# A change to a kernel

A Trainium2 kernel in raw Bass. Each change is traced through the code before it is run; then its result is given, and at the end why.

## The inputs

From the reference program:

~~~python
kernel_name = 'mk_decoder_preln_d2_seqx_r8_45b320'
~~~

The reference program's inputs, by name, type and shape:

~~~text
x: float32 [1, 1024, 128]
ctx_768: float32 [1, 6404, 96]
mask_BxS_bf1: bool [1, 1024]
mask_BxS2_bf1: bool [1, 6404]
L0_attn_norm_w: float32 [128]
L0_attn_in_proj_w: float32 [512, 128]
L0_attn_conv_w: float32 [256, 4]
L0_attn_conv_b: float32 [256]
L0_attn_x_proj_w: float32 [40, 256]
L0_attn_dt_proj_w: float32 [256, 8]
L0_attn_dt_proj_b: float32 [256]
L0_attn_A_log: float32 [256, 16]
L0_attn_D: float32 [256]
L0_attn_out_proj_w: float32 [128, 256]
L0_xattn_Wq: float32 [128, 128]
L0_xattn_bq: float32 [128]
L0_xattn_Wk: float32 [96, 128]
L0_xattn_bk: float32 [128]
L0_xattn_Wv: float32 [96, 128]
L0_xattn_bv: float32 [128]
L0_ffn_gate_w: float32 [128, 8]
L0_ffn_gate_b: float32 [8]
L0_ffn_expert_w: float32 [8, 128, 128]
L0_ffn_expert_b: float32 [8, 128]
L1_attn_WQ: float32 [128, 128]
L1_attn_WK: float32 [128, 128]
L1_attn_WV: float32 [128, 128]
L1_xattn_Wq: float32 [128, 128]
L1_xattn_Wk: float32 [96, 128]
L1_xattn_Wv: float32 [96, 128]
L1_xattn_W_film_in: float32 [128, 256]
L1_xattn_b_film_in: float32 [256]
L1_xattn_W_film_out: float32 [128, 256]
L1_xattn_b_film_out: float32 [256]
L1_xattn_g_norm_in: float32 [128]
L1_xattn_b_norm_in: float32 [128]
L1_xattn_g_norm_out: float32 [128]
L1_xattn_b_norm_out: float32 [128]
L1_xattn_g_ffn: float32 [128]
L1_xattn_b_ffn: float32 [128]
L1_xattn_W1: float32 [128, 512]
L1_xattn_b1: float32 [512]
L1_xattn_W2: float32 [512, 128]
L1_xattn_b2: float32 [128]
L1_xattn_log_dt: float32 [128]
L1_xattn_A_re: float32 [128, 64]
L1_xattn_A_im: float32 [128, 64]
L1_xattn_C_re: float32 [128, 64]
L1_xattn_C_im: float32 [128, 64]
L1_xattn_D_skip: float32 [128]
L1_xattn_mod_gate: float32 []
L1_ffn_ln1_w: float32 [128]
L1_ffn_ln2_w: float32 [128]
L1_ffn_Wq: float32 [128, 128]
L1_ffn_bq: float32 [128]
L1_ffn_Wk: float32 [128, 32]
L1_ffn_bk: float32 [32]
L1_ffn_Wv: float32 [128, 32]
L1_ffn_bv: float32 [32]
L1_ffn_qn_w: float32 [8]
L1_ffn_kn_w: float32 [8]
L1_ffn_Wg: float32 [8, 8]
L1_ffn_bg: float32 [8]
L1_ffn_Wo: float32 [128, 128]
L1_ffn_bo: float32 [128]
L1_ffn_Wr: float32 [128, 8]
L1_ffn_br: float32 [8]
L1_ffn_W1: float32 [8, 128, 512]
L1_ffn_b1: float32 [8, 512]
L1_ffn_W2: float32 [8, 256, 128]
L1_ffn_b2: float32 [8, 128]
~~~

## The kernel

This version passes the check below. Parts that the changes do not touch are left out, as marked.

~~~python
import itertools
from contextlib import ExitStack
import numpy as np
import concourse.bass as bass
from concourse import mybir
ALU = mybir.AluOpType
ACT = mybir.ActivationFunctionType
# ... lines 8 to 13 stand in the diff
D = 128
NT = S // P
S2 = 6404
DC = 96
HALF = 512
LN_EPS = 1e-5
# ... lines 20 to 24 left out
class Memory:
# ... lines 26 to 28 left out
    def sb(self, name, shape, dt=F32):
        return self.ctx.enter_context(self.nc.sbuf_tensor(f"{self.name}_{name}", shape, dt))
    def sem(self, name):
        handle = self.nc.alloc_semaphore(f"{self.name}_{name}")
        self.used.append(handle)
        return handle
def chained(eng, sem):
    count = [0]
    def link(ins):
        count[0] += 1
        ins.then_inc(sem, 1)
        eng.wait_ge(sem, count[0])
# ... lines 41 to 44 left out
def normalise(dve, link, x, stats, mv, rstd, var_ready, root_ready, xn, ready, second_eps=None,
              second=None):
# ... lines 47 to 75 left out
def mamba(nc, g, t, m):
    DI, NS, DR = 2 * D, 16, D // 16
    NC = DI // P
    TAPS = 4
    ps = g["psum"]
# ... lines 81 to 101 left out
    hT = m.sb("hT", [P, S + TAPS - 1])
# ... lines 103 to 111 left out
    rest = m.sb("rest", [BC3, S])
    hi = m.sb("hi", [BC3, S], BF16)
# ... lines 114 to 124 left out
    h_ready, xn_ready, hT_psum, hT_ready, raw_done, tap_done, z_done, xi_copied, z_ready, conv_done, xi_ready = (
        m.sem(n) for n in ("h_ready", "xn_ready", "hT_psum", "hT_ready", "raw_done", "tap_done", "z_done",
                           "xi_copied", "z_ready", "conv_done", "xi_ready"))
    taps_ready, bc_done, dt_copied, bc_read, split_ready, dt_done, abs_ready, relu_ready = (
        m.sem(n) for n in ("taps_ready", "bc_done", "dt_copied", "bc_read", "split_ready", "dt_done", "abs_ready",
                           "relu_ready"))
    soft_ready, delta_ready, du_ready, x_added = (
        m.sem(n) for n in ("soft_ready", "delta_ready", "du_ready", "x_added"))
    b_bcast, c_bcast, b_copied, decay_ready, drive_ready, scanned, read_ready, summed = (
        m.sem(n) for n in ("b_bcast", "c_bcast", "b_copied", "decay_ready", "drive_ready",
                           "scanned", "read_ready", "summed"))
# ... lines 136 to 285 left out
            transpose_tiles(pe, h, g["ident"][:], ps, h_ready, hT_psum)
# ... lines 287 to 436 left out
    k["rows"] = m.sb("s4d_rows", [P, HALF])
    k["ident"] = g["ident"]
    k["sem"] = {n: m.sem(f"s4d_{n}") for n in (
        "loaded", "dt_ready", "parts_ready", "small_ready", "small_done", "j_ready", "j_done",
        "left_ready", "i_ready", "sin_done", "grown", "decayed", "powers", "zeroed", "k_rows", "rows_copied",
        "k_psum", "k_ready")}
# ... lines 443 to 445 left out
    loaded = k["sem"]["loaded"]
# ... lines 447 to 453 left out
    sem = k["sem"]
# ... lines 455 to 471 left out
    link(dve.scalar_tensor_tensor(out=k["grow"][:], in0=k["tanh"][:], scalar=2.0, in1=k["tmp"][:],
                                  op0=ALU.mult, op1=ALU.mult))
    cos_b, sin_b, sin_half = k["angle"][:, 0, :], k["angle"][:, 1, :], k["angle"][:, 2, :]
    tt(k["er"][:], k["grow"][:], cos_b, ALU.mult)
    link(dve.scalar_tensor_tensor(out=k["tmp"][:], in0=sin_half, scalar=-2.0, in1=sin_half,
                                  op0=ALU.mult, op1=ALU.mult))
    tt(k["er"][:], k["er"][:], k["tmp"][:], ALU.add)
    link(dve.scalar_tensor_tensor(out=k["ei"][:], in0=k["grow"][:], scalar=1.0, in1=sin_b,
                                  op0=ALU.add, op1=ALU.mult))
# ... lines 481 to 544 left out
    sem = k["sem"]
# ... lines 546 to 555 left out
    sem = k["sem"]
# ... lines 557 to 579 left out
    sem = k["sem"]
# ... lines 581 to 583 left out
    act.activation(k["rows"][:], bank, ACT.Copy).then_inc(sem["rows_copied"], 1)
def s4d_copy_kernel(act, k, bank, r):
    sem = k["sem"]
# ... lines 587 to 590 left out
    sem = k["sem"]
# ... lines 592 to 600 left out
        last = pe.matmul(bank[32 * (c % 4):32 * (c % 4) + NT, slot * P:(slot + 1) * P], k["left"][:, d, :],
                         k["i_angle"][:, q % RING_Q, c, :], start=True, stop=True,
                         tile_position=(0, 32 * (c % 4)))
    last.then_inc(sem["k_rows"], 1)
def s4d_turn(pe, k, bank, r):
    sem = k["sem"]
# ... lines 607 to 610 left out
        last = pe.transpose(bank[:, slot * P:(slot + 1) * P], k["rows"][:, slot * P:(slot + 1) * P],
                            k["ident"][:])
    last.then_inc(sem["k_psum"], 1)
KT = -(-S2 // P)
K_LAST = S2 - (KT - 1) * P
# ... lines 616 to 628 left out
            "rest": m.sb("film_rest", [P, KEY_RESTS, CHUNK]),
            "hi": m.sb("film_hi", [P, KEY_PARTS, CHUNK], BF16),
            "mid": m.sb("film_mid", [P, KEY_PARTS, CHUNK], BF16),
            "low": m.sb("film_low", [P, KEY_PARTS, CHUNK], BF16),
            "stored": [m.sem(f"film_stored_{r}") for r in range(KEY_PARTS)],
            "sem": {n: m.sem(f"film_{n}") for n in sems}}
# ... lines 635 to 637 left out
                 ).then_inc(f["sem"]["mask_loaded"], 16)
def film_key_store(sp, g, f):
    sem = f["sem"]
# ... lines 641 to 655 left out
    sem = f["sem"]
# ... lines 657 to 660 left out
        pe.wait_ge(sem["rest_ready"], u)
    for b in range(0, w, HALF):
        cols = min(HALF, w - b)
        last = pe.matmul(banks[:, b // HALF, 0:cols], f["w"][:], ctx_T[0:DC, c + b:c + b + cols],
                         start=True, stop=True)
    last.then_inc(sem["psum"], 1)
def film_key_scalar(act, f, wide):
    sem = f["sem"]
    def middle(u):
        w = UNITS[u][1]
        act.wait_ge(sem["rest_ready"], u + 1)
# ... lines 672 to 675 left out
        act.wait_ge(sem["psum"], u + 1)
        film_key_slot(act, f, u)
        act.activation(f["hi"][:, u % KEY_PARTS, 0:w], wide[:, 0:w], ACT.Copy).then_inc(sem["hi_ready"], 1)
        middle(u)
def film_key_vector(dve, f, wide, u):
    sem = f["sem"]
# ... lines 682 to 685 left out
    dve.tensor_tensor(f["rest"][:, u % KEY_RESTS, 0:w], wide[:, 0:w], f["hi"][:, u % KEY_PARTS, 0:w],
                      ALU.subtract).then_inc(sem["rest_ready"], 1)
def film_key_pool(pool, f):
    sem = f["sem"]
# ... lines 690 to 711 left out
NH, DH = 4, 32
def cross_attention(nc, g, t, m):
    CA = DC + 1
    ps = g["psum"]
# ... lines 716 to 735 left out
    chain_dve, chain_pool = m.sem("chain_dve"), m.sem("chain_pool")
    var_ready, root_ready, xn_ready, xT_psum, xT_ready = (
        m.sem(n) for n in ("var_ready", "root_ready", "xn_ready", "xT_psum", "xT_ready"))
    q_done, q_ready, qc_done, qc_ready, score_done, max_read, top_ready = (
        m.sem(n) for n in ("q_done", "q_ready", "qc_done", "qc_ready", "score_done", "max_read",
                           "top_ready"))
    shift_done, shift_ready, prob_psum, prob_ready, pv_done, sum_ready, out_done = (
        m.sem(n) for n in ("shift_done", "shift_ready", "prob_psum", "prob_ready", "pv_done",
                           "sum_ready", "out_done"))
# ... lines 745 to 755 left out
    def pair(n):
        return ps[:, n:n + 2, :].rearrange("p b n -> p (b n)")
# ... lines 758 to 807 left out
            transpose_tiles(pe, xn, g["ident"][:], ps, xn_ready, xT_psum)
# ... lines 809 to 906 left out
def threshold_experts(nc, g, t, m):
    NE = 8
    THRESHOLD = 0.1
    ps = g["psum"]
# ... lines 911 to 914 left out
    logits = m.sb("logits", [P, NT, NE])
# ... lines 916 to 921 left out
    kept = m.sb("kept", [P, NT, NE])
    best = m.sb("best", [P, NT])
# ... lines 924 to 929 left out
    kept_ready, kT_psum, kT_ready, bias_done = (
        m.sem(n) for n in ("kept_ready", "kT_psum", "kT_ready", "bias_done"))
    loaded, chain_dve = m.sem("loaded"), m.sem("chain_dve")
    var_ready, root_ready, xn_ready, xT_psum, xT_ready = (
        m.sem(n) for n in ("var_ready", "root_ready", "xn_ready", "xT_psum", "xT_ready"))
    gate_done, shifted, exp_ready, expert_done, scaled_ready = (
        m.sem(n) for n in ("gate_done", "shifted", "exp_ready", "expert_done", "scaled_ready"))
    first_added, mixed_ready, mixed_added, chain_pool = (
        m.sem(n) for n in ("first_added", "mixed_ready", "mixed_added", "chain_pool"))
    N_LOADS = 4
    def spread(v):
        return v.unsqueeze(2).to_broadcast([P, NT, NE])
# ... lines 942 to 996 left out
            transpose_tiles(pe, xn, g["ident"][:], ps, xn_ready, xT_psum)
# ... lines 998 to 1056 left out
def causal_attention(nc, g, t, m):
    SCALE = float(D) ** -0.5
    ps = g["psum"]
# ... lines 1060 to 1074 left out
    chain_dve = m.sem("chain_dve")
    var_ready, root_ready, xn_ready, xT_psum, xT_ready = (
        m.sem(n) for n in ("var_ready", "root_ready", "xn_ready", "xT_psum", "xT_ready"))
    q_done, k_done, v_done, q_ready, k_ready, v_ready = (
        m.sem(n) for n in ("q_done", "k_done", "v_done", "q_ready", "k_ready", "v_ready"))
    score_done, low_ready, exp_ready, pT_psum, pT_ready, out_done, added = (
        m.sem(n) for n in ("score_done", "low_ready", "exp_ready",
                           "pT_psum", "pT_ready", "out_done", "added"))
# ... lines 1083 to 1097 left out
            def finish(j):
                i = TILES[j]
                dve.wait_ge(exp_ready, j + 1)
                link(dve.reciprocal(share[:, i:i + 1], total[:, i:i + 1]))
                dve.wait_ge(out_done, j + 1)
                dve.scalar_tensor_tensor(out=g["x"][:, i, :], in0=ps[:, 6 + j % 2, 0:D],
                                         scalar=share[:, i:i + 1], in1=g["x"][:, i, :],
                                         op0=ALU.mult, op1=ALU.add).then_inc(added, 1)
# ... lines 1106 to 1122 left out
            transpose_tiles(pe, xn, g["ident"][:], ps, xn_ready, xT_psum)
# ... lines 1124 to 1148 left out
            def turn(j):
                n = TILES[j] + 1
                pe.wait_ge(exp_ready, j + 1)
                if j >= 1:
                    pe.wait_ge(pT_ready, j)
                for k in range(n):
                    last = pe.transpose(ps[:, 4 + k // 4, (k % 4) * P:(k % 4 + 1) * P],
                                        score[:, j % 2, k * P:(k + 1) * P], g["ident"][:])
                last.then_inc(pT_psum, 1)
# ... lines 1158 to 1210 left out
TOP = 32
# ... lines 1212 to 1219 left out
def film_context(nc, g, t, m):
    a = {"qa": m.sb("qa", [P, NH, S], BF16), "qb": m.sb("qb", [P, NH, S], BF16),
# ... lines 1222 to 1227 left out
         "q_rows": nc.dram_tensor("q_rows", (3, P, S), BF16).ap(), "other_tiles": m.sem("other_tiles"),
         "ffn_loaded": m.sem("ffn_loaded"),
         "w_vf_store": nc.dram_tensor("film_w_vf", (DC, 4 * D), F32).ap(),
         "kf_store": nc.dram_tensor("film_kf", (P, N_SLOT * 2 * D), F32).ap(),
         "u_store": nc.dram_tensor("film_u", (P, NT * D), F32).ap()}
# ... lines 1233 to 1592 left out
        def turn(n, part):
            if part == 0:
                pe.wait_ge(mean_ready, n + 1)
                if n >= 1:
                    pe.wait_ge(mT_ready, n)
            for b, r in tiles(PIECES[n % NCH][1])[2 * part:2 * part + 2]:
                last = pe.transpose(ps[0:r, 6, b:b + P], mean[:, n % MEANS, b:b + r], g["ident"][:])
            i, u = divmod(n, NCH)
            if part == 1 and u == NCH - 1 and i >= 1:
                last = pe.transpose(ps[0:DC, 6, 3 * P:4 * P], c_tok[:], g["ident"][:])
            if part == 1:
                last.then_inc(mT_psum, 1)
# ... lines 1605 to 1742 left out
NF = 2 * S
# ... lines 1744 to 1746 left out
N_SLOT, N_EVEN = len(SLOTS), 5
# ... lines 1748 to 2158 left out
def film_out_ffn(nc, g, t, m, a):
    HID = 4 * D
    NH_ = HID // P
    ps = g["psum"]
    w1, b1, w2, b2, g_ffn, b_ffn, gain, shift = (
        a["ffn"][n] for n in ("w1", "b1", "w2", "b2", "g_ffn", "b_ffn", "gain", "shift"))
    warm = m.sb("warm", [P, 1])
    xt = m.sb("xt", [P, NT, D])
    h = m.sb("h", [P, NT, D])
    hT = m.sb("hT", [P, S])
    act_T = m.sb("act_T", [P, NH_, S])
# ... lines 2170 to 2173 left out
    chain_dve, h_ready, hT_psum, hT_ready, u_done, act_ready, out_done, normed = (
# ... lines 2175 to 2179 left out
    def tiles(v):
        return v.unsqueeze(1).to_broadcast([P, NT, D])
    with nc.Block() as block:
        @block.vector
        def _(dve):
# ... lines 2185 to 2191 left out
            for n in range(2):
                rows = slice(4 * n, 4 * n + 4)
# ... lines 2194 to 2202 left out
        def _(act):
            root(act, norm[0]["rstd"], 1, var_ready[0], root_ready[0])
            act.activation(warm[:], b_ffn, ACT.Gelu)
            for n in range(2):
                act.wait_ge(hT_psum, 4 * (n + 1))
                act.activation(hT[:, n * HALF:(n + 1) * HALF], ps[:, n, :], ACT.Identity,
                               scale=g_ffn[:, 0:1], bias=b_ffn[:, 0:1]).then_inc(hT_ready, 1)
            for unit in range(2 * NH_):
                n, q = divmod(unit, NH_)
                act.wait_ge(u_done, unit + 1)
                act.activation(act_T[:, q, n * HALF:(n + 1) * HALF], u_bank(unit), ACT.Gelu,
                               bias=b1[:, q:q + 1]).then_inc(act_ready, 1)
            root(act, norm[1]["rstd"], 1, var_ready[1], root_ready[1])
        @block.tensor
        def _(pe):
            transpose_tiles(pe, h, g["ident"][:], ps, h_ready, hT_psum)
            for unit in range(2 * NH_):
                n, q = divmod(unit, NH_)
                if q == 0:
                    pe.wait_ge(hT_ready, n + 1)
                if unit >= U_BANKS:
                    pe.wait_ge(act_ready, unit - U_BANKS + 1)
                pe.matmul(u_bank(unit), w1[:, q * P:(q + 1) * P], hT[:, n * HALF:(n + 1) * HALF], start=True,
                          stop=True).then_inc(u_done, 1)
            for n in range(2):
                pe.wait_ge(act_ready, NH_ * (n + 1))
                for i in range(4 * n, 4 * n + 4):
                    for q in range(NH_):
                        last = pe.matmul(ps[:, 6 + n, (i % 4) * D:(i % 4 + 1) * D], act_T[:, q, i * P:(i + 1) * P],
                                         w2[:, q, :], start=q == 0, stop=q == NH_ - 1)
                last.then_inc(out_done, 1)
HQ, HKV, HD = 16, 4, 8
HQK = HQ + HKV
PARTS9 = 9 * HD
# ... lines 2237 to 2249 stand in the diff
        a["split"] = mm.sb("split", [P, NT, HQK, SPLIT], BF16)
        a["v"] = mm.sb("v", [P, NT, HKV, OUT])
        for name in ("ident", "above", "below"):
            a[name] = mm.sb(name, [P, P], BF16)
        with ExitStack() as inner:
            gqa_project(nc, g, t, Memory(nc, inner, "gqa_project"), a)
# ... lines 2256 to 2262 left out
def gqa_project(nc, g, t, m, a):
    ps = g["psum"]
    WQKV = (HQ + 2 * HKV) * HD
    w, bias = m.sb("w", [P, WQKV]), m.sb("bias", [P, WQKV])
    ln_w = m.sb("ln_w", [P, 1])
    cos, sin = m.sb("cos", [P, NT, HD // 2]), m.sb("sin", [P, NT, HD // 2])
    qn_w, kn_w = m.sb("qn_w", [P, HD]), m.sb("kn_w", [P, HD])
    stats, mv, rstd = m.sb("stats", [P, NT, 6]), m.sb("mv", [P, NT, 2]), m.sb("rstd", [P, NT, 2])
    h, hT = m.sb("h", [P, NT, D]), m.sb("hT", [P, S])
    qkv = m.sb("qkv", [P, NT, HQ + 2 * HKV, HD])
    turned = m.sb("turned", [P, NT, HQK, HD])
    half = m.sb("half", [P, 2, NT, HQK, HD // 2])
    square = m.sb("square", [P, NT * HQK, HD])
    scale = m.sb("scale", [P, NT * HQK])
    eps = m.sb("eps", [P, 1])
    part = m.sb("part", [P, 3, NT, HQK, HD], BF16)
    rest = m.sb("rest", [P, NT, HQK, HD])
    loaded, chain_dve, var_ready, root_ready, h_ready, hT_psum, hT_ready = (
        m.sem(n) for n in ("loaded", "chain_dve", "var_ready", "root_ready", "h_ready", "hT_psum", "hT_ready"))
    qkv_done, qkv_ready, turned_ready, square_ready, scale_ready, weighted, part_ready = (
        m.sem(n) for n in ("qkv_done", "qkv_ready", "turned_ready", "square_ready", "scale_ready", "weighted",
# ... lines 2284 to 2288 left out
    with nc.Block() as block:
        @block.sync
        def _(sp):
            for dst, src in ((w[:], t["L1_Wqkv"]), (bias[:], t["L1_bqkv"].to_broadcast([P, WQKV])),
                             (ln_w[:], t["L1_ffn_ln1_w"].unsqueeze(1)),
                             (cos[:], t["rope_cos"].rearrange("(i p) c -> p i c", p=P)),
                             (sin[:], t["rope_sin"].rearrange("(i p) c -> p i c", p=P)),
                             (qn_w[:], t["L1_ffn_qn_w"].unsqueeze(0).to_broadcast([P, HD])),
# ... lines 2297 to 2314 stand in the diff
                             t["L1_ffn_Wg"]).then_inc(a["prefetched"], 16)
        @block.vector
        def _(dve):
            link = chained(dve, chain_dve)
            link(dve.memset(eps[:], 1e-6))
            normalise(dve, link, g["x"], stats, mv, rstd, var_ready, root_ready, a["xn"], h_ready,
                      1e-6, h)
            HH = HD // 2
            dve.wait_ge(loaded, 16 * N_LOADS)
            for n in range(2):
                half_rows = slice(4 * n, 4 * n + 4)
                for b in range(2 * n, 2 * n + 2):
                    dve.wait_ge(qkv_done, 2 * (b + 1))
                    dve.tensor_tensor(qkv[:, 2 * b:2 * b + 2].rearrange("p i h c -> p i (h c)"),
                                      ps[:, 4 + b, 0:2 * WQKV].rearrange("p (i n) -> p i n", i=2),
                                      bias[:].unsqueeze(1).to_broadcast([P, 2, WQKV]), ALU.add).then_inc(qkv_ready, 1)
                dve.wait_ge(qkv_ready, 2 * (n + 1))
                x1 = qkv[:, half_rows, 0:HQK, 0:HH]
# ... lines 2333 to 2341 left out
                rows = turned[:, half_rows]
# ... lines 2343 to 2345 left out
            dve.reduce_sum(scale[:], square[:], AX).then_inc(square_ready, 1)
            dve.wait_ge(scale_ready, 1)
# ... lines 2348 to 2350 left out
            dve.tensor_copy(part[:, 0], turned[:]).then_inc(part_ready, 1)
            dve.wait_ge(part_ready, 1)
            link(dve.tensor_tensor(rest[:], turned[:], part[:, 0], ALU.subtract))
            dve.tensor_copy(part[:, 1], rest[:]).then_inc(part_ready, 1)
            dve.wait_ge(part_ready, 2)
            dve.tensor_tensor(part[:, 2], rest[:], part[:, 1], ALU.subtract).then_inc(part_ready, 1)
# ... lines 2357 to 2389 left out
        def _(act):
            root(act, rstd, 2, var_ready, root_ready)
            act.wait_ge(loaded, 16 * N_LOADS)
            for n in range(2):
                act.wait_ge(hT_psum, 4 * (n + 1))
                act.activation(hT[:, n * HALF:(n + 1) * HALF], ps[:, n, :], ACT.Copy,
                               scale=ln_w[:, 0:1]).then_inc(hT_ready, 1)
# ... lines 2397 to 2411 left out
def gqa_attend(nc, g, t, m, a):
    SCALE = float(HD) ** -0.5
    ps = g["psum"]
    split = a["split"]
    ident, above, below = a["ident"], a["above"], a["below"]
# ... lines 2417 to 2420 left out
    rest = m.sb("rest", [P, 2, NT])
    prob = m.sb("prob", [P, 2, NT, S])
    chain_dve = m.sem("chain_dve")
# ... lines 2424 to 2428 left out
    def pair(n, cols):
        return ps[:, n:n + 2, :].rearrange("p b n -> p (b n)")[:, 0:cols]
# ... lines 2431 to 2433 left out
    def pieces(h, k):
        def count(k):
            return -(-(S - k * P) // HALF)
        first = h * sum(map(count, range(NT))) + sum(map(count, range(k)))
# ... lines 2438 to 2445 left out
    with nc.Block() as block:
        @block.tensor
        def _(pe):
            def turn(head, rows, done, bank=turned_bank):
                for i in range(NT):
                    last = pe.transpose(bank[0:rows, i * P:(i + 1) * P], split[:, i, head, 0:rows],
                                        ident[:])
                last.then_inc(done, 1)
# ... lines 2454 to 2523 left out
        def _(dve):
# ... lines 2525 to 2527 left out
            for step in range(STEPS + 1):
                h, k = divmod(step - OUT_LAG - NT, NT)
                if k == 0 and 0 <= h < HQ:
                    dve.wait_ge(pv_done, h + 1)
                    rows = a["stack"][64 * (h % 2):64 * (h % 2) + 64, h // 2, :]
# ... lines 2533 to 2549 left out
        def _(act):
# ... lines 2551 to 2557 left out
            for step in range(STEPS):
# ... lines 2559 to 2566 left out
                if 0 <= h < HQ:
                    if h >= 2 and k == 0:
                        act.wait_ge(pv_done, h - 1)
                    for n, q, w in pieces(h, k):
                        act.wait_ge(prob_psum, n + 1)
                        act.activation(prob[:, h % 2, k, q:q + w], ps[:, 4 + n % 2, 0:w], ACT.Exp,
                                       scale=SCALE).then_inc(prob_ready, 1)
def gqa_output(nc, g, t, m, a):
# ... lines 2575 to 2577 left out
    chain_dve, oT_psum, oT_ready, gate_done, gate_ready, gT_ready, out_done = (
# ... lines 2579 to 2582 left out
    turned, o_ready = m.sem("turned"), m.sem("o_ready")
    with nc.Block() as block:
        @block.tensor
        def _(pe):
# ... lines 2587 to 2591 left out
            pe.wait_ge(o_ready, HQ)
            for i in range(NT):
                pe.transpose(ps[:, i // 4, (i % 4) * P:(i % 4 + 1) * P], o[:, i, :],
                             g["ident"][:]).then_inc(oT_psum, 1)
            pe.wait_ge(a["prefetched"], 16 * N_PREFETCH)
            for n in range(2):
                pe.wait_ge(oT_ready, n + 1)
                pe.matmul(ps[:, 2 + n, :], w_g[:], oT[:, n * HALF:(n + 1) * HALF], start=True,
                          stop=True).then_inc(gate_done, 1)
# ... lines 2601 to 2605 left out
        def _(act):
            for n in range(2):
                act.wait_ge(oT_psum, 4 * (n + 1))
                act.activation(oT[:, n * HALF:(n + 1) * HALF], ps[:, n, :], ACT.Copy).then_inc(oT_ready, 1)
            for n in range(2):
                act.wait_ge(gate_done, n + 1)
                act.activation(gate_T[:, n * HALF:(n + 1) * HALF], ps[:, 2 + n, :], ACT.Sigmoid,
                               bias=b_g[:, 0:1]).then_inc(gate_ready, 1)
        @block.vector
        def _(dve):
            link = chained(dve, chain_dve)
            for k in range(HQ // 2):
                dve.wait_ge(turned, k + 1)
# ... lines 2619 to 2627 left out
            dve.wait_ge(o_ready, HQ)
            dve.wait_ge(a["prefetched"], 16 * N_PREFETCH)
            link(dve.tensor_tensor(a["xn"][:], a["xn"][:], b_o[:].unsqueeze(1).to_broadcast([P, NT, D]), ALU.add))
            for n in range(2):
                cols = slice(n * HALF, (n + 1) * HALF)
                dve.wait_ge(oT_ready, n + 1)
                dve.wait_ge(gate_ready, n + 1)
                dve.tensor_tensor(gT[:, cols], oT[:, cols], gate_T[:, cols], ALU.mult).then_inc(gT_ready, 1)
            for n in range(2):
                rows = slice(4 * n, 4 * n + 4)
                dve.wait_ge(out_done, 4 * (n + 1))
                dve.tensor_tensor(a["xn"][:, rows, :], a["xn"][:, rows, :],
                                  ps[:, 6 + n, :].rearrange("p (i d) -> p i d", d=D), ALU.add)
# ... lines 2641 to 2669 stand in the diff
            link = chained(dve, chain_dve)
            for i in range(NT):
                last = dve.bn_stats(stats[:, i, :], x1[:, i, :])
            link(last)
            for i in range(NT):
                last = dve.bn_aggr(mv[:, i, :], stats[:, i, :])
            link(last)
            link(dve.tensor_tensor(scale[:], mv[:, :, 0], mv[:, :, 0], ALU.mult))
            dve.scalar_tensor_tensor(out=scale[:], in0=scale[:], scalar=1e-6, in1=mv[:, :, 1],
                                     op0=ALU.add, op1=ALU.add).then_inc(scale_sq, 1)
            dve.wait_ge(scale_ready, 1)
            link(dve.reciprocal(scale[:], scale[:]))
# ... lines 2682 to 2749 stand in the diff
            act.activation(scale[:], scale[:], ACT.Sqrt).then_inc(scale_ready, 1)
            for n in range(2):
# ... lines 2752 to 2822 stand in the diff
    k = np.array(SLOTS)[None, :, None] + NR * np.arange(P)[None, None, :]
    turns = 2.0 * np.pi * (np.arange(P)[:, None, None] * k % NF) / NF
    ahead = np.stack([np.cos(turns), np.sin(turns), -np.sin(turns)], 2).astype(np.float32)
# ... lines 2826 to 2832 stand in the diff
            "above_diagonal": above, "ident": np.eye(P, dtype=np.float32), "onehot3": onehot3}
def laid_out(a):
    w = {k: v for k, v in a.items() if k.startswith("L")}
    w["x"] = a["x"].reshape(S, D)
    w["ctx"] = a["ctx_768"].reshape(S2, DC)
# ... lines 2838 to 2852 left out
    w["text_mask"] = a["mask_BxS_bf1"].reshape(S).view(np.uint8)
    for n in ("A_re", "A_im", "C_re", "C_im"):
        w[f"s4d_{n.lower()}"] = np.tile(a[f"L1_xattn_{n}"].T, (2, 1))
    w["mod_gate"] = a["L1_xattn_mod_gate"].reshape(1, 1)
    w["L1_b1_T"] = a["L1_xattn_b1"].reshape(4, P).T
# ... lines 2858 to 2864 stand in the diff
def decoder(nc, t):
    g = {}
    with ExitStack() as whole:
        g["psum"] = whole.enter_context(nc.psum_tensor("psum", [P, 8, HALF], F32))
        g["x"] = whole.enter_context(nc.sbuf_tensor("residual", [P, NT, D], F32))
        g["ident"] = whole.enter_context(nc.sbuf_tensor("ident", [P, P], F32))
        g["ones"] = whole.enter_context(nc.sbuf_tensor("ones", [1, HALF], F32))
# ... lines 2872 to 2877 stand in the diff
        g["ctx_T"] = first.enter_context(nc.sbuf_tensor("ctx_T", [DC + 1, S2], F32))
        Memory.used.clear()
        for part in PARTS:
            with ExitStack() as ctx:
                part(nc, g, t, Memory(nc, ctx, part.__name__))
# ... lines 2883 to 2916 left out
~~~

## The check

Each version is built for the chip and then run in the instruction-level simulator with its race detector on. The run must end, and the outputs must be finite and agree with the reference within bounds. A version can fail by a data race, a semaphore race, a deadlock, NaN or inf, wrong values, a read of memory that it has not written, or a refusal by the build. The simulator fills memory that was never written with NaN and refuses most reads of bytes that still belong to an earlier tile.

## Change 1, to the kernel above

~~~diff
--- before.py
+++ after.py
@@ -8,6 +8,8 @@
 F32 = mybir.dt.float32
 BF16 = mybir.dt.bfloat16
 U8 = mybir.dt.uint8
+I32 = mybir.dt.int32
+U32 = mybir.dt.uint32
 AX = mybir.AxisListType.X
 P = 128
 S = 1024
@@ -2237,13 +2239,21 @@
 SPLIT = PARTS9 + 3
 OUT = HD + 1
 NE, EH = 8, 256
-N_PREFETCH = 11 + HQ
+N_PREFETCH = 10 + HQ
+NTE = NT + NE - 1
+ROW = 2 * D + 4
+W1_AT, W2_AT, B1_AT, B2_AT, EW = 0, 2 * EH, 2 * EH + 2 * D, 2 * EH + 2 * D + 4, 2 * EH + 3 * D + 4
+PLAN = {"before": (0, P), "steps": (P, P + NT), "upto": (P + NT, P + NT + NE * NE),
+        "slots": (P + NT + NE * NE, P + NT + NE * NE + NTE)}
 def gqa_experts(nc, g, t, m):
     a = {"xn": m.sb("xn", [P, NT, D]), "stack": m.sb("stack", [P, HQ // 2, HALF])}
     a["weights"] = {n: m.sb(n, s) for n, s in (
         ("w_g", [P, D]), ("b_g", [P, 1]), ("w_o", [P, D]), ("b_o", [P, D]),
-        ("ln_w", [P, 1]), ("w_r", [P, NE]), ("b_r", [P, NE]), ("order", [P, NE]),
-        ("w1", [P, NE, 2 * EH]), ("b1", [P, NE, 4]), ("w2", [P, NE, 2, D]), ("b2", [NE, D]))}
+        ("ln_w", [P, 1]), ("w_r", [P, NE]), ("b_r", [P, NE]), ("order", [P, NE]))}
+    a["plan"] = m.sb("plan", [P, PLAN["slots"][1]])
+    a["ids"] = m.sb("ids", [P, NT], I32)
+    a["blank"] = m.sb("blank", [P, ROW])
+    a["blank_loaded"] = m.sem("blank_loaded")
     a["zeroed"], a["prefetched"] = m.sem("zeroed"), m.sem("prefetched")
     with ExitStack() as ctx:
         mm = Memory(nc, ctx, "gqa")
@@ -2297,18 +2307,18 @@
                              (kn_w[:], t["L1_ffn_kn_w"].unsqueeze(0).to_broadcast([P, HD])),
                              (masks_f[:, 0, :], t["above_diagonal"]), (masks_f[:, 1, :], t["below_diagonal"])):
                 sp.dma_start(dst, src).then_inc(loaded, 16)
+            sp.dma_start(a["blank"][:], t["blank_rows"]).then_inc(a["blank_loaded"], 16)
             wt = a["weights"]
             for dst, src in ((wt["b_g"][:], t["L1_bg_rep"].rearrange("o d -> d o")), (wt["w_o"][:], t["L1_ffn_Wo"]),
                              (wt["b_o"][:], broadcast_row("L1_ffn_bo", t)),
                              (wt["ln_w"][:], t["L1_ffn_ln2_w"].unsqueeze(1)),
                              (wt["w_r"][:], t["L1_ffn_Wr"]), (wt["b_r"][:], t["L1_ffn_br"].unsqueeze(0).to_broadcast([P, NE])),
                              (wt["order"][:], t["order"]),
-                             (wt["w1"][:], t["L1_ffn_W1"].rearrange("e p n -> p e n")),
-                             (wt["w2"][:], t["L1_ffn_W2"].rearrange("e (q p) d -> p e q d", p=P)),
-                             (wt["b2"][:], t["L1_ffn_b2"])):
+                             (a["plan"][:], t["dispatch_plan"]), (a["ids"][:], t["token_ids"])):
                 sp.dma_start(dst, src).then_inc(a["prefetched"], 16)
-            sp.dma_start(wt["b1"][:], t["L1_eb1_T"].rearrange("(e q p) -> p e q", e=NE, p=P),
-                         allow_slow_non_contiguous=True).then_inc(a["prefetched"], 16)
+            sp.wait_ge(a["blank_loaded"], 16)
+            sp.dma_start(g["slots"].rearrange("(k p) c -> p k c", p=P),
+                         a["blank"][:].unsqueeze(1).to_broadcast([P, NTE, ROW])).then_inc(a["prefetched"], 16)
             sp.wait_ge(a["zeroed"], 1)
             for h in range(HQ):
                 sp.dma_start(wt["w_g"][h * HD:(h + 1) * HD, h * HD:(h + 1) * HD],
@@ -2641,29 +2651,45 @@
 def top_expert(nc, g, t, m, a):
     ps = g["psum"]
     x1 = a["xn"]
-    ln_w, w_r, b_r, w1, b1, w2, b2, order = (
-        a["weights"][n] for n in ("ln_w", "w_r", "b_r", "w1", "b1", "w2", "b2", "order"))
+    ln_w, w_r, b_r, order = (a["weights"][n] for n in ("ln_w", "w_r", "b_r", "order"))
+    plan = {n: a["plan"][:, lo:hi] for n, (lo, hi) in PLAN.items()}
+    upto = plan["upto"].rearrange("p (e n) -> p e n", n=NE)
+    weights = m.sb("weights", [P, NTE, EW])
     stats, mv = m.sb("stats", [P, NT, 6]), m.sb("mv", [P, NT, 2])
     scale = m.sb("scale", [P, NT])
-    h, hT = m.sb("h", [P, NT, D]), m.sb("hT", [P, S])
+    rows, slot_rows = m.sb("rows", [P, NT, ROW]), m.sb("slot_rows", [P, NTE, ROW])
+    h, rest = rows[:, :, 0:D], rows[:, :, D:2 * D]
+    hT = m.sb("hT", [P, S])
+    ones = m.sb("ones", [P, P])
     best = m.sb("best", [P, NT])
-    rank = m.sb("rank", [P, NT, NE])
-    own = m.sb("own", [P, NT, NE])
-    logits = m.sb("logits", [P, NT, NE])
-    sig = m.sb("sig", [P, 2, S])
-    act_T = m.sb("act_T", [P, 2, 2, S])
-    kept = m.sb("kept", [P, 2, NT, D])
-    own_T = m.sb("own_T", [NE, S])
-    oT_psum, oT_ready, bias_done, bias_read, result, stored = (
-        m.sem(n) for n in ("oT_psum", "oT_ready", "bias_done", "bias_read", "result", "stored"))
-    CHOOSE_AT, BIAS_AT = 0, 2
-    chain_dve, scale_sq, scale_ready, h_ready, hT_psum, hT_ready, logit_done = (
-        m.sem(n) for n in ("chain_dve", "scale_sq", "scale_ready", "h_ready",
-                           "hT_psum", "hT_ready", "logit_done"))
-    u_done, sig_ready, act_ready, y_done, y_read, added, sum_ready = (
-        m.sem(n) for n in ("u_done", "sig_ready", "act_ready", "y_done", "y_read", "added", "sum_ready"))
-    def pair(n):
-        return ps[:, 2 * n:2 * n + 2, :].rearrange("p b n -> p (b n)")
+    rank, logits = m.sb("rank", [P, NT, NE]), m.sb("logits", [P, NT, NE])
+    own = m.sb("own", [P, NT + 1, NE])
+    more, upto_tiles = m.sb("more", [P, NE, NT]), m.sb("upto_tiles", [P, NE, NE])
+    tiles, ends, starts = m.sb("tiles", [P, NE]), m.sb("ends", [P, NE]), m.sb("starts", [P, NE])
+    place, place_f, place_u = m.sb("place", [P, NT, NE]), m.sb("place_f", [P, NT]), m.sb("place_u", [P, NT], U32)
+    past, owner_f = m.sb("past", [P, NTE, NE - 1]), m.sb("owner_f", [P, NTE])
+    owner = m.sb("owner", [P, NTE], I32)
+    warm = m.sb("warm", [P, 1])
+    slot_T, sig, act_T = m.sb("slot_T", [P, NTE, P]), m.sb("sig", [P, NTE, 2, P]), m.sb("act_T", [P, NTE, 2, P])
+    result = m.sb("result", [P, NTE, D])
+    chain_dve, scale_sq, scale_ready, h_ready, hT_psum, hT_ready, logit_done, consts_set, rest_ready, ids_set = (
+        m.sem(n) for n in ("chain_dve", "scale_sq", "scale_ready", "h_ready", "hT_psum", "hT_ready", "logit_done",
+                           "consts_set", "rest_ready", "ids_set"))
+    own_ready, counted, place_ready, owner_ready, scattered = (
+        m.sem(n) for n in ("own_ready", "counted", "place_ready", "owner_ready", "scattered"))
+    turn_done, turned, gate_done, value_done, sig_ready, act_ready, y_done, result_ready, stored = (
+        m.sem(n) for n in ("turn_done", "turned", "gate_done", "value_done", "sig_ready", "act_ready", "y_done",
+                           "result_ready", "stored"))
+    GROUPS = ((0, 2), (2, 6), (6, NTE))
+    weights_read = [m.sem(f"weights_read{k}") for k in range(NTE)]
+    group_read = [m.sem(f"group_read{n}") for n in range(len(GROUPS))]
+    COUNT_BANK, TURN_BANK, FIRST_BANK, SECOND_BANK = 7, 0, 1, 4
+    def gate_out(k, q):
+        return ps[:, FIRST_BANK + k % 3, 2 * q * P:(2 * q + 1) * P]
+    def value_out(k, q):
+        return ps[:, FIRST_BANK + k % 3, (2 * q + 1) * P:(2 * q + 2) * P]
+    def second_out(k):
+        return ps[:, SECOND_BANK + k % 2, 0:D]
     with nc.Block() as block:
         @block.vector
         def _(dve):
@@ -2682,68 +2708,77 @@
             for i in range(NT):
                 dve.tensor_scalar(h[:, i, :], x1[:, i, :], scale[:, i:i + 1], None,
                                   ALU.mult).then_inc(h_ready, 1)
-            link(dve.tensor_tensor(g["x"][:], g["x"][:], x1[:], ALU.add))
             def spread(v):
                 return v.unsqueeze(2).to_broadcast([P, NT, NE])
-            def choose():
-                dve.wait_ge(logit_done, 1)
-                link(dve.tensor_tensor(logits[:], ps[:, 6, 0:NT * NE].rearrange("p (i e) -> p i e", e=NE),
-                                       b_r[:].unsqueeze(1).to_broadcast([P, NT, NE]), ALU.add))
-                link(dve.reduce_max(best[:], logits[:], AX))
-                link(dve.tensor_tensor(rank[:], logits[:], spread(best[:]), ALU.is_equal))
-                link(dve.tensor_tensor(rank[:], rank[:], order[:].unsqueeze(1).to_broadcast([P, NT, NE]), ALU.mult))
-                link(dve.reduce_max(best[:], rank[:], AX))
-                dve.tensor_tensor(own[:], rank[:], spread(best[:]), ALU.is_equal).then_inc(sum_ready, 1)
-                dve.wait_ge(sum_ready, 1)
-            def add_bias():
-                dve.wait_ge(bias_done, 1)
-                dve.tensor_tensor(g["x"][:], g["x"][:], pair(3).rearrange("p (i d) -> p i d", d=D),
-                                  ALU.add).then_inc(bias_read, 1)
-            def keep(e):
-                dve.wait_ge(y_done, e + 1)
-                if e >= 2:
-                    dve.wait_ge(added, e - 1)
-                dve.tensor_tensor(kept[:, e % 2], pair(3).rearrange("p (i d) -> p i d", d=D),
-                                  own[:, :, e:e + 1].to_broadcast([P, NT, D]), ALU.mult).then_inc(y_read, 1)
-            for e in range(NE):
+            dve.wait_ge(logit_done, 1)
+            link(dve.tensor_tensor(logits[:], ps[:, 6, 0:NT * NE].rearrange("p (i e) -> p i e", e=NE),
+                                   b_r[:].unsqueeze(1).to_broadcast([P, NT, NE]), ALU.add))
+            link(dve.reduce_max(best[:], logits[:], AX))
+            link(dve.tensor_tensor(rank[:], logits[:], spread(best[:]), ALU.is_equal))
+            link(dve.tensor_tensor(rank[:], rank[:], order[:].unsqueeze(1).to_broadcast([P, NT, NE]), ALU.mult))
+            link(dve.reduce_max(best[:], rank[:], AX))
+            dve.wait_ge(consts_set, 2)
+            dve.tensor_tensor(own[:, 0:NT], rank[:], spread(best[:]), ALU.is_equal).then_inc(own_ready, 1)
+            dve.wait_ge(counted, 1)
+            before = ps[:, COUNT_BANK, 0:NT * NE].rearrange("p (i e) -> p i e", e=NE)
+            number = ps[:, COUNT_BANK, NT * NE:(NT + 1) * NE]
+            link(dve.tensor_tensor(more[:], number.unsqueeze(2).to_broadcast([P, NE, NT]),
+                                   plan["steps"].unsqueeze(1).to_broadcast([P, NE, NT]), ALU.is_gt))
+            link(dve.reduce_sum(tiles[:], more[:], AX))
+            link(dve.tensor_tensor(upto_tiles[:], tiles[:].unsqueeze(1).to_broadcast([P, NE, NE]), upto, ALU.mult))
+            link(dve.reduce_sum(ends[:], upto_tiles[:], AX))
+            link(dve.tensor_tensor(starts[:], ends[:], tiles[:], ALU.subtract))
+            link(dve.scalar_tensor_tensor(out=place[:], in0=starts[:].unsqueeze(1).to_broadcast([P, NT, NE]),
+                                          scalar=float(P), in1=before, op0=ALU.mult, op1=ALU.add))
+            dve.wait_ge(own_ready, 1)
+            link(dve.tensor_tensor(place[:], place[:], own[:, 0:NT], ALU.mult))
+            link(dve.reduce_sum(place_f[:], place[:], AX))
+            dve.tensor_copy(place_u[:], place_f[:]).then_inc(place_ready, 1)
+            link(dve.tensor_tensor(past[:], plan["slots"].unsqueeze(2).to_broadcast([P, NTE, NE - 1]),
+                                   ends[:, 0:NE - 1].unsqueeze(1).to_broadcast([P, NTE, NE - 1]), ALU.is_ge))
+            link(dve.reduce_sum(owner_f[:], past[:], AX))
+            dve.tensor_copy(owner[:], owner_f[:]).then_inc(owner_ready, 1)
+            def finish(k):
+                dve.wait_ge(y_done, k + 1)
+                dve.tensor_tensor(result[:, k, :], second_out(k), slot_rows[:, k, D:2 * D],
+                                  ALU.add).then_inc(result_ready, 1)
+            for k in range(NTE):
                 for q in range(2):
-                    n = 2 * e + q
-                    dve.wait_ge(u_done, 2 * n + 2)
-                    dve.wait_ge(sig_ready, n + 1)
-                    if e >= 2:
-                        dve.wait_ge(y_done, e - 1)
-                    dve.scalar_tensor_tensor(out=act_T[:, e % 2, q, :], in0=pair((2 * n + 1) % 3),
-                                             scalar=b1[:, e, q:q + 1], in1=sig[:, q, :],
-                                             op0=ALU.add, op1=ALU.mult).then_inc(act_ready, 1)
-                    if n == CHOOSE_AT:
-                        choose()
-                    if n == BIAS_AT:
-                        add_bias()
-                if e >= 1:
-                    keep(e - 1)
-            e = NE - 1
-            dve.wait_ge(y_done, e + 1)
-            dve.wait_ge(added, e)
-            for n in range(2):
-                rows = slice(4 * n, 4 * n + 4)
-                link(dve.tensor_tensor(kept[:, e % 2, rows], ps[:, 6 + n, :].rearrange("p (i d) -> p i d", d=D),
-                                       own[:, rows, e:e + 1].to_broadcast([P, 4, D]), ALU.mult))
-                dve.tensor_tensor(g["x"][:, rows], g["x"][:, rows], kept[:, e % 2, rows],
-                                  ALU.add).then_inc(result, 1)
+                    dve.wait_ge(value_done, 2 * k + q + 1)
+                    dve.wait_ge(sig_ready, 2 * k + q + 1)
+                    dve.scalar_tensor_tensor(out=act_T[:, k, q, :], in0=value_out(k, q), scalar=weights[:, k, B1_AT + q:B1_AT + q + 1],
+                                             in1=sig[:, k, q, :], op0=ALU.add, op1=ALU.mult).then_inc(act_ready, 1)
+                if k >= 1:
+                    finish(k - 1)
+            finish(NTE - 1)
         @block.sync
         def _(sp):
-            out = t["out"].rearrange("(i p) d -> p i d", p=P)
-            for n in range(2):
-                sp.wait_ge(result, n + 1)
-                sp.dma_start(out[:, 4 * n:4 * n + 4], g["x"][:, 4 * n:4 * n + 4]).then_inc(stored, 16)
-            sp.wait_ge(stored, 32)
+            sp.wait_ge(owner_ready, 1)
+            for k in range(NTE):
+                expert = sp.value_load(owner[0:1, k:k + 1], min_val=0, max_val=NE - 1)
+                sp.dma_start(weights[:, k, :], t["L1_expert_w"][bass.ds(expert, 1)].rearrange("o p n -> p (o n)")
+                             ).then_inc(weights_read[k], 16)
+            sp.wait_ge(stored, 16 * NTE)
         @block.gpsimd
         def _(pool):
-            pool.wait_ge(bias_read, 1)
-            for e in range(NE - 1):
-                pool.wait_ge(y_read, e + 1)
-                pool.tensor_tensor(g["x"][:], g["x"][:], kept[:, e % 2], ALU.add).then_inc(added, 1)
-                pool.wait_ge(added, e + 1)
+            pool.memset(ones[:], 1.0).then_inc(consts_set, 1)
+            pool.memset(own[:, NT, :], 0.0).then_inc(consts_set, 1)
+            pool.memset(rows[:, :, 2 * D:ROW], 0.0).then_inc(consts_set, 1)
+            pool.wait_ge(consts_set, 3)
+            pool.tensor_copy(rows[:, :, 2 * D:2 * D + 1].bitcast(I32), a["ids"][:].unsqueeze(2)).then_inc(ids_set, 1)
+            pool.tensor_tensor(rest, g["x"][:], x1[:], ALU.add).then_inc(rest_ready, 1)
+            pool.wait_ge(ids_set, 1)
+            pool.wait_ge(rest_ready, 1)
+            pool.wait_ge(h_ready, NT)
+            pool.wait_ge(place_ready, 1)
+            for i in range(NT):
+                pool.indirect_dma_start(g["slots"], bass.IndirectOffsetOnAxis(ap=place_u[:, i:i + 1], axis=0),
+                                        rows[:, i, :], None).then_inc(scattered, 16)
+            for k in range(NTE):
+                pool.wait_ge(result_ready, k + 1)
+                pool.indirect_dma_start(
+                    t["out"], bass.IndirectOffsetOnAxis(ap=slot_rows[:, k, 2 * D:2 * D + 1].bitcast(U32), axis=0),
+                    result[:, k, :], None, bounds_check=S - 1, oob_is_err=False).then_inc(stored, 16)
         @block.scalar
         def _(act):
             act.wait_ge(scale_sq, 1)
@@ -2752,71 +2787,76 @@
                 act.wait_ge(hT_psum, 4 * (n + 1))
                 act.activation(hT[:, n * HALF:(n + 1) * HALF], ps[:, n, :], ACT.Copy,
                                scale=ln_w[:, 0:1]).then_inc(hT_ready, 1)
-            for e in range(NE):
+            act.activation(warm[:], ln_w[:], ACT.Sigmoid)
+            act.wait_ge(scattered, 16 * NT)
+            for n, (lo, hi) in enumerate(GROUPS):
+                act.dma_start(slot_rows[:, lo:hi, :],
+                              g["slots"][lo * P:hi * P, :].rearrange("(k p) c -> p k c", p=P)
+                              ).then_inc(group_read[n], 16)
+            def copy_turned(k):
+                act.wait_ge(turn_done, k + 1)
+                act.activation(slot_T[:, k, :], ps[:, TURN_BANK, k % 4 * P:(k % 4 + 1) * P], ACT.Copy,
+                               scale=ln_w[:, 0:1]).then_inc(turned, 1)
+            copy_turned(0)
+            for k in range(NTE):
+                if k + 1 < NTE:
+                    copy_turned(k + 1)
                 for q in range(2):
-                    n = 2 * e + q
-                    act.wait_ge(u_done, 2 * n + 1)
-                    if n >= 2:
-                        act.wait_ge(act_ready, n - 1)
-                    act.activation(sig[:, q, :], pair((2 * n) % 3), ACT.Sigmoid,
-                                   bias=b1[:, e, 2 + q:3 + q]).then_inc(sig_ready, 1)
-                    if n == CHOOSE_AT + 1:
-                        act.wait_ge(oT_psum, 1)
-                        act.activation(own_T[:], pair(3)[0:NE, :], ACT.Copy).then_inc(oT_ready, 1)
+                    act.wait_ge(gate_done, 2 * k + q + 1)
+                    act.activation(sig[:, k, q, :], gate_out(k, q), ACT.Sigmoid,
+                                   bias=weights[:, k, B1_AT + 2 + q:B1_AT + 3 + q]).then_inc(sig_ready, 1)
         @block.tensor
         def _(pe):
             transpose_tiles(pe, h, g["ident"][:], ps, h_ready, hT_psum)
-            def route():
-                for i in range(NT):
-                    last = pe.matmul(ps[:, 6, i * NE:(i + 1) * NE], hT[:, i * P:(i + 1) * P], w_r[:], start=True,
-                                     stop=True)
-                last.then_inc(logit_done, 1)
-            def turn_own():
-                pe.wait_ge(sum_ready, 1)
-                for i in range(NT):
-                    last = pe.transpose(ps[0:NE, 6 + i // 4, (i % 4) * P:(i % 4 + 1) * P], own[:, i, :],
-                                        g["ident"][:])
-                last.then_inc(oT_psum, 1)
-            def own_bias():
-                pe.wait_ge(oT_ready, 1)
-                for i in range(NT):
-                    last = pe.matmul(ps[:, 6 + i // 4, (i % 4) * D:(i % 4 + 1) * D],
-                                     own_T[:, i * P:(i + 1) * P], b2[:], start=True, stop=True)
-                last.then_inc(bias_done, 1)
             pe.wait_ge(hT_ready, 2)
-            def expert_out(e):
-                pe.wait_ge(act_ready, 2 * (e + 1))
-                if e >= 1:
-                    pe.wait_ge(y_read, e)
-                else:
-                    pe.wait_ge(bias_read, 1)
-                for i in range(NT):
-                    out = ps[:, 6 + i // 4, (i % 4) * D:(i % 4 + 1) * D]
-                    for q in range(2):
-                        last = pe.matmul(out, act_T[:, e % 2, q, i * P:(i + 1) * P], w2[:, e, q, :],
-                                         start=q == 0, stop=q == 1)
+            for i in range(NT):
+                last = pe.matmul(ps[:, 6, i * NE:(i + 1) * NE], hT[:, i * P:(i + 1) * P], w_r[:], start=True,
+                                 stop=True)
+            last.then_inc(logit_done, 1)
+            pe.wait_ge(consts_set, 2)
+            pe.wait_ge(own_ready, 1)
+            pe.matmul(ps[:, COUNT_BANK, 0:(NT + 1) * NE], plan["before"], own[:].rearrange("p i e -> p (i e)"),
+                      start=True, stop=False)
+            for i in range(NT):
+                last = pe.matmul(ps[:, COUNT_BANK, (i + 1) * NE:(NT + 1) * NE], ones[:],
+                                 own[:, i:i + 1, :].to_broadcast([P, NT - i, NE]), start=False, stop=i == NT - 1)
+            last.then_inc(counted, 1)
+            def turn(k):
+                for n, (lo, _) in enumerate(GROUPS):
+                    if k == lo:
+                        pe.wait_ge(group_read[n], 16)
+                if k >= 4:
+                    pe.wait_ge(turned, k - 3)
+                pe.transpose(ps[:, TURN_BANK, k % 4 * P:(k % 4 + 1) * P], slot_rows[:, k, 0:D],
+                             g["ident"][:]).then_inc(turn_done, 1)
+            def first_layer(k):
+                pe.wait_ge(turned, k + 1)
+                pe.wait_ge(weights_read[k], 16)
+                if k >= 3:
+                    pe.wait_ge(act_ready, 2 * (k - 2))
+                for q in range(2):
+                    for out, unit, done in ((gate_out(k, q), 2 + q, gate_done), (value_out(k, q), q, value_done)):
+                        pe.matmul(out, weights[:, k, W1_AT + unit * P:W1_AT + (unit + 1) * P], slot_T[:, k, :],
+                                  start=True, stop=True).then_inc(done, 1)
+            def second_layer(k):
+                if k >= 2:
+                    pe.wait_ge(result_ready, k - 1)
+                pe.matmul(second_out(k), g["ones"][0:1, 0:P], weights[0:1, k, B2_AT:B2_AT + D],
+                          start=True, stop=False)
+                for q in range(2):
+                    pe.wait_ge(act_ready, 2 * k + q + 1)
+                    last = pe.matmul(second_out(k), act_T[:, k, q, :],
+                                     weights[:, k, W2_AT + q * D:W2_AT + (q + 1) * D], start=False, stop=q == 1)
                 last.then_inc(y_done, 1)
-            for e in range(NE):
-                for q in range(2):
-                    for k in (2 + q, q):
-                        n = 2 * (2 * e + q) + (k < 2)
-                        if n >= 3:
-                            pe.wait_ge(sig_ready, (n - 3) // 2 + 1)
-                            if (n - 3) % 2:
-                                pe.wait_ge(act_ready, (n - 3) // 2 + 1)
-                        for c in range(2):
-                            last = pe.matmul(ps[:, 2 * (n % 3) + c, :], w1[:, e, k * P:(k + 1) * P],
-                                             hT[:, c * HALF:(c + 1) * HALF], start=True, stop=True)
-                        last.then_inc(u_done, 1)
-                    if 2 * e + q == CHOOSE_AT:
-                        route()
-                    if 2 * e + q == CHOOSE_AT + 1:
-                        turn_own()
-                    if 2 * e + q == BIAS_AT:
-                        own_bias()
-                if e >= 1:
-                    expert_out(e - 1)
-            expert_out(NE - 1)
+            turn(0)
+            turn(1)
+            for k in range(NTE):
+                first_layer(k)
+                if k + 2 < NTE:
+                    turn(k + 2)
+                if k >= 1:
+                    second_layer(k - 1)
+            second_layer(NTE - 1)
 def shape_constants():
     onehot3 = np.tile(np.eye(32, dtype=np.float32), (3, 1))
     above = np.triu(np.full((P, P), NEG, np.float32), 1)
@@ -2826,7 +2866,14 @@
     index = np.concatenate([np.arange(P), P * np.arange(NT)]).astype(np.float32)
     quarter = np.where(np.arange(P) < P // 2, 0.25, 0.0).astype(np.float32).reshape(P, 1)
     freqs = np.outer(np.arange(S), 1.0 / 10000.0 ** (np.arange(0, HD, 2) / HD)).astype(np.float32)
-    return {"rope_cos": np.cos(freqs), "rope_sin": np.sin(freqs), "below_diagonal": above.T,
+    upto = np.tril(np.ones((8, 8))).reshape(-1)
+    plan = np.concatenate([np.triu(np.ones((P, P)), 1),
+                           np.tile(np.concatenate([P * np.arange(NT), upto, np.arange(NTE)]), (P, 1))], 1)
+    blank = np.zeros((P, ROW), np.int32)
+    blank[:, 2 * D] = 2 * S - 1
+    return {"dispatch_plan": plan.astype(np.float32), "blank_rows": blank.view(np.float32),
+            "token_ids": np.arange(S, dtype=np.int32).reshape(NT, P).T,
+            "rope_cos": np.cos(freqs), "rope_sin": np.sin(freqs), "below_diagonal": above.T,
             "order": np.tile(np.arange(8, 0, -1, dtype=np.float32), (P, 1)),
             "dft_ahead": ahead, "dft_back": ahead.transpose(3, 1, 2, 0),
             "s4d_index": np.tile(index, (P, 1)), "s4d_quarter": quarter,
@@ -2858,7 +2905,9 @@
     w["L1_Wqkv"] = np.concatenate([a[f"L1_ffn_W{k}"] for k in "qkv"], 1)
     w["L1_bqkv"] = np.concatenate([a[f"L1_ffn_b{k}"] for k in "qkv"]).reshape(1, -1)
     w["L1_bg_rep"] = np.tile(a["L1_ffn_bg"], HQ).reshape(1, -1)
-    w["L1_eb1_T"] = a["L1_ffn_b1"].reshape(-1)
+    w["L1_expert_w"] = np.concatenate([
+        a["L1_ffn_W1"], a["L1_ffn_W2"].reshape(NE, 2, P, D).transpose(0, 2, 1, 3).reshape(NE, P, 2 * D),
+        a["L1_ffn_b1"].reshape(NE, 4, P).transpose(0, 2, 1), np.repeat(a["L1_ffn_b2"][:, None, :], P, 1)], 2)
     w.update(shape_constants())
     return w
 PARTS = [mamba, cross_attention, threshold_experts, causal_attention, film_context, gqa_experts]
@@ -2872,6 +2921,7 @@
         g["ctx_rows"] = whole.enter_context(nc.sbuf_tensor("ctx_rows", [P, KT, DC + 1], F32))
         g["k_tok"] = whole.enter_context(nc.sbuf_tensor("s4d_k_tok", [P, NT, D], F32))
         g["k_rows"] = nc.dram_tensor("film_k_rows", (3, P, S2), BF16).ap()
+        g["slots"] = nc.dram_tensor("expert_slots", (NTE * P, ROW), F32).ap()
         g["mask_row"] = nc.dram_tensor("film_mask_row", (1, S2), BF16).ap()
         first = whole.enter_context(ExitStack())
         film = whole.enter_context(ExitStack())
~~~

### Trace

1. Hunks in order.
 - Header: adds I32 and U32.
 - Constants: N_PREFETCH 10+HQ, NTE=15, ROW=260, EW=900, and the PLAN ranges, ending at 128+8+64+15=215. The resident w1, b1, w2 and b2 go; plan, ids, blank and `blank_loaded` arrive.
 - `gqa_project` sync: loads blank, plan and ids, then fills DRAM `slots`.
 - `top_expert` declarations: new buffers, PSUM banks 0 (turn), 1-3 (first layer), 4-5 (second), 7 (count), and new semaphores.
 - `top_expert` body: vector, sync, gpsimd, scalar and tensor are rewritten for routing, scatter, per-tile experts and scatter to `out`.
 - Host: `dispatch_plan`, `blank_rows`, `token_ids`, `L1_expert_w`. Decoder: `g["slots"]`.

2. Prefetch count. The list holds b_g, w_o, b_o, ln_w, w_r, b_r, order, plan and ids: 9. The slot fill makes 10, and HQ pieces of w_g follow. This equals `10 + HQ`. The fill reads blank after `sp.wait_ge(a["blank_loaded"], 16)`.

3. Layout. EW = 512 + 256 + 4 + 128 = 900; the offsets are 0, 512, 768 and 772. The host concatenates W1 (512), W2 (256), b1 (4) and b2 (128) in that order. W1 units `2 + q` (gate) and `q` (value) match the removed loop, as do biases 2+q and q.

4. Space. New large tiles per partition: weights 54000, slot_rows 15600, rows 8320, slot_T 7680, sig 15360, act_T 15360, result 7680, hT 4096, ones 512: 128608 bytes, plus about 2600 of small ones. Resident gqa tiles are about 24050, and the printed whole-kernel tiles 4096+512+2048+19788+4096=30540. That is about 185800 of about 212,800. If `ctx_T` (25616) still lived, the sum would be about 211400; where `first` closes is left out. No overflow follows from the printed lines.

5. Routing arithmetic. "before" is strictly upper triangular, so the first matmul gives each token its predecessors within its tile. Trip i adds tile i's totals to columns (i+1)*8 to 72; trip 7 writes 64:72, leaving expert totals there. `own[:, NT, :]` is zero and ready through `consts_set` 2, since Pool issues ones, own, rows in that order. Tiles is ceil(n/128); the sum is at most 8+7=15. Owner counts `slots >= ends` over seven experts, so it lies in 0..7. Every place is below 1920. The values hold.

6. Does the first matmul's `stop=False` on columns 0:8 matter? Flag last_mm has no observable effect on hardware per the Trainium skill's PSUM page, and `counted` is on the last matmul.

7. Pool. `rows[:, :, 2 * D:ROW]` is zeroed, `consts_set` 3 is waited for, then ids are copied as I32. The scatter waits for `ids_set`, `rest_ready`, `h_ready` 8 and `place_ready`, covering every byte of a row. Blank rows were landed by `prefetched`, which vector waits for in `gqa_output` before it can reach `place_ready`. Scatter destinations differ per token. Blank index 2047 exceeds 1023 and is skipped through `oob_is_err=False`.

8. Scalar waits `scattered` 128, all eight scatters, before reading slots. Groups (0,2), (2,6), (6,15) each have their own semaphore, waited for by PE at k = 0, 2, 6. Vector and Pool reads of `slot_rows` come after through `y_done` and `result_ready`. Weights have one semaphore per slot, and scalar and vector reach them through `gate_done` and `value_done`.

9. Deadlock? PE runs turn 0, 1; first 0; turn 2; first 1; turn 3; second 0; first 2; turn 4 (needs `turned` 1), and so on. Scalar runs copy 0, copy 1, sig 0, copy 2, sig 1. First(3) waits `act_ready` 2, produced from slot 0. The tail: second(14) waits `result_ready` 13, that is finish(12), which vector issues in trip 13. Nothing waits in a cycle.

10. Banks in the first layer. `gate_out(k, q)` and `value_out(k, q)` both lie in `FIRST_BANK + k % 3`, columns 0:128, 128:256, 256:384 and 384:512. For k=0 PE issues gate 0 (gate_done 1), value 0, gate 1, value 1, all into bank 1 across all 128 partitions, with no wait between them. Scalar passes `act.wait_ge(gate_done, 1)` and reads columns 0:128 of bank 1. Is PE's value 0 write ordered against that read? `first_layer` waits `act_ready` only for k >= 3, and only for k-3. No line orders them.

11. The Trainium skill's PSUM page says two engines on one bank and quadrant collide even at disjoint columns, reads against reads included, and that the hardware does not arbitrate. Vector adds a second case: after `value_done` 1 and `sig_ready` 1 it reads value 0 in bank 1 while scalar may read gate 1 there. The removed code kept gate and value in separate bank pairs, `pair((2 * n) % 3)` and `pair((2 * n + 1) % 3)`.

12. Bank 0 repeats it. Turn(1) may write columns 128:256 of bank 0 while scalar copies columns 0:128 after `turn_done` 1; the wait `turned, k - 3` begins at k=4 and protects only the same columns. Banks 4 and 5 alternate behind `result_ready` and are clean, and count bank 7 is read only after `counted`.

13. Other open points: the last matmuls of the count use a stride-0 three-dim moving operand against a two-dim output; the element counts agree (trip 0: 64 and 64). The 15 `value_load` calls use sequencer registers whose limit is not printed. Neither yields a definite refusal.

14. Weighing: the values, counts and waits on identical bytes close. What stays open is unordered two-engine access to a shared bank, first in bank 0 between turn(1) and copy 0, then in banks 1-3 on every slot. The first-layer case recurs under nearly any timing. The forecast is a PSUM bank conflict, reported as a data race; a pass would require the detector to compare only overlapping bytes.

Verdict before the run: it fails with a data race (chance of passing: 42 in 100).

### Result

The version failed with a data race.

~~~text
PsumBankConflict: PSUM bank conflict (core 0): Activation READ(psum) and the earlier PE WRITE(psum) both use PSUM bank 0, partitions 0-31, and nothing orders them: the earlier instruction is PE instruction #4910 and engine Activation is only synchronized with PE instructions through #4909.
Prior Instruction I-23871 :  PE Matmult out=[dt.float32@psum_set+128:[[4096, 128], [1, 128]]] in=[dt.float32@ident_set:[[128, 128], [1, 128]], dt.float32@top_expert_slot_rows_set+260:[[3900, 128], [1, 128]]] start_tensor_calc=True stop_tensor_calc=True is_transpose=True tile_size=(128, 128) tile_position=(0, 0)  update:S[top_expert_turn_done]++1
Current Instruction I-23742 : ACT Activation wait:S[top_expert_turn_done]>=1 out=[dt.float32@top_expert_slot_T_set:[[1920, 128], [1, 128]]] in=[dt.float32@psum_set:[[4096, 128], [1, 128]], 0, dt.float32@gqa_experts_ln_w_set:[[1, 128], [1, 1]], 0] func=ActivationFunctionType.Copy  update:S[top_expert_turned]++1
~~~

## Trying a fix

Step 12 found this fault: PE #4910 is turn(1), writing columns 128:256 of bank 0, while Activation's copy 0 has synchronized only through #4909, turn(0). Steps 10 and 11 found the same slip in banks 1-3. Each shared bank needs one reading engine, with complete writes before its reads.

~~~diff
--- before.py
+++ after.py
@@ -2684,11 +2684,13 @@
     weights_read = [m.sem(f"weights_read{k}") for k in range(NTE)]
     group_read = [m.sem(f"group_read{n}") for n in range(len(GROUPS))]
-    COUNT_BANK, TURN_BANK, FIRST_BANK, SECOND_BANK = 7, 0, 1, 4
+    COUNT_BANK, TURN_BANK, GATE_BANK, VALUE_BANK, SECOND_BANK = 7, 0, 1, 3, 5
+    def turn_out(k):
+        return ps[:, TURN_BANK + 6 * (k % 2), 0:P]
     def gate_out(k, q):
-        return ps[:, FIRST_BANK + k % 3, 2 * q * P:(2 * q + 1) * P]
+        return ps[:, GATE_BANK + k % 2, q * P:(q + 1) * P]
     def value_out(k, q):
-        return ps[:, FIRST_BANK + k % 3, (2 * q + 1) * P:(2 * q + 2) * P]
+        return ps[:, VALUE_BANK + k % 2, q * P:(q + 1) * P]
     def second_out(k):
-        return ps[:, SECOND_BANK + k % 2, 0:D]
+        return ps[:, SECOND_BANK + 2 * (k % 2), 0:D]
     with nc.Block() as block:
         @block.vector
@@ -2745,5 +2747,5 @@
             for k in range(NTE):
                 for q in range(2):
-                    dve.wait_ge(value_done, 2 * k + q + 1)
+                    dve.wait_ge(value_done, 2 * k + 2)
                     dve.wait_ge(sig_ready, 2 * k + q + 1)
                     dve.scalar_tensor_tensor(out=act_T[:, k, q, :], in0=value_out(k, q), scalar=weights[:, k, B1_AT + q:B1_AT + q + 1],
@@ -2796,5 +2798,5 @@
             def copy_turned(k):
                 act.wait_ge(turn_done, k + 1)
-                act.activation(slot_T[:, k, :], ps[:, TURN_BANK, k % 4 * P:(k % 4 + 1) * P], ACT.Copy,
+                act.activation(slot_T[:, k, :], turn_out(k), ACT.Copy,
                                scale=ln_w[:, 0:1]).then_inc(turned, 1)
             copy_turned(0)
@@ -2803,5 +2805,5 @@
                     copy_turned(k + 1)
                 for q in range(2):
-                    act.wait_ge(gate_done, 2 * k + q + 1)
+                    act.wait_ge(gate_done, 2 * k + 2)
                     act.activation(sig[:, k, q, :], gate_out(k, q), ACT.Sigmoid,
                                    bias=weights[:, k, B1_AT + 2 + q:B1_AT + 3 + q]).then_inc(sig_ready, 1)
@@ -2826,13 +2828,13 @@
                     if k == lo:
                         pe.wait_ge(group_read[n], 16)
-                if k >= 4:
-                    pe.wait_ge(turned, k - 3)
-                pe.transpose(ps[:, TURN_BANK, k % 4 * P:(k % 4 + 1) * P], slot_rows[:, k, 0:D],
+                if k >= 2:
+                    pe.wait_ge(turned, k - 1)
+                pe.transpose(turn_out(k), slot_rows[:, k, 0:D],
                              g["ident"][:]).then_inc(turn_done, 1)
             def first_layer(k):
                 pe.wait_ge(turned, k + 1)
                 pe.wait_ge(weights_read[k], 16)
-                if k >= 3:
-                    pe.wait_ge(act_ready, 2 * (k - 2))
+                if k >= 2:
+                    pe.wait_ge(act_ready, 2 * (k - 1))
                 for q in range(2):
                     for out, unit, done in ((gate_out(k, q), 2 + q, gate_done), (value_out(k, q), q, value_done)):
~~~

Turns alternate banks 0 and 6, gates 1 and 2, values 3 and 4, second outputs 5 and 7. Readers wait for both halves; reuse waits for the preceding reader. Logit and count reads in banks 6 and 7 precede reuse through `own_ready` and `act_ready`. The new PE waits close no cycle: `first_layer` and `second_layer` already require those counts. Expert arithmetic and the output scatter may still hide a fault, but a pass is likely. Chance of passing: 83 in 100.

The patched version passed the check.

The run confirms that the reported turn conflict is gone and that the check finds no other fault in the patched version, which was not run on a chip. The sentence before the patch that each shared bank needs one reading engine is too strict, as is its call for complete writes before the reads: an order between the accesses, either way, is enough. In the patched version vector and scalar both read bank 6, ordered through `own_ready` and `turn_done`. The patch cures the fault: the gate and value edits mend steps 10 and 11, which no run tested alone. It gives up the overlap of the two halves: sigmoid `q=0` now waits for both gate matmuls. The smaller rings add no order, because earlier PE waits already require those counts. The printed lines show no further place to mend.

## Why change 1 failed

The deciding rule is in the Trainium skill's PSUM page: two engines on one bank and quadrant collide even at disjoint columns. A chip would be harmed where the accesses overlap: the page gives `PSUM_COLLISION` and mostly wrong data for the reader.

Before the change, `u_done` came after both matmuls that filled a pair of banks. From `n >= 3`, reuse of a pair waited for its reader through `sig_ready` or `act_ready`.

The trace in hindsight. Step 12 names the reported pair, and step 14 ranks it first.

The result settles step 14's condition: the checker does not compare only overlapping bytes, since the pair touches disjoint columns. It also shows that the doubts of steps 4 and 13, which rested partly on left-out lines, gave no refusal, because the program was built and simulated.

The second fault, in steps 10 and 11, was not reached by the failing run. It stands in that version's code: gate and value shared bank `FIRST_BANK + k % 3`. The patched version does not have it. The two lie in separate banks, their readers wait for `gate_done` and `value_done` at `2 * k + 2`, and `act_ready` at `2 * (k - 1)` guards reuse. That one wait covers the scalar reads too, because vector waits for `sig_ready` before it raises `act_ready`.

To carry over. When several small PSUM outputs are packed into column slices of one bank, check that any two accesses by different engines to that bank and quadrant are ordered, reads against reads included. Either the write waits for the read or the read waits for the write. A wait that orders only the accesses to the same columns is not enough.
